# A change to a kernel

A Trainium2 kernel in raw Bass. Each change is traced through the code before it is run; then its result is given, and at the end why.

## The inputs

From the reference program:

~~~python
kernel_name = 'mk_audio_tower_d1_tok_audfeat1024_r4_648c46'
~~~

The reference program's inputs, by name, type and shape:

~~~text
x: float32 [8, 375, 128]
L0_tok_W: float32 [256, 640]
L0_tok_b: float32 [256]
L0_tok_gamma: float32 [256]
L0_tok_beta: float32 [256]
L0_tok_running_mean: float32 [256]
L0_tok_running_var: float32 [256]
L0_attn_attn_W: float32 [256, 768]
L0_attn_attn_b: float32 [768]
L0_attn_out_W: float32 [256, 256]
L0_attn_out_b: float32 [256]
L0_ffn_gate_w: float32 [16, 256]
L0_ffn_w1: float32 [16, 128, 256]
L0_ffn_w3: float32 [16, 128, 256]
L0_ffn_w2: float32 [16, 256, 128]
L0_ffn_sw1: float32 [128, 256]
L0_ffn_sw3: float32 [128, 256]
L0_ffn_sw2: float32 [256, 128]
~~~

## The kernel

This version passes the check below. Parts that the changes do not touch are left out, as marked.

~~~python
from contextlib import ExitStack
import numpy as np
import concourse.bass as bass
from concourse import mybir
B, T_IN, FEAT = 8, 375, 128
CONTEXT = 5
T = T_IN - (CONTEXT - 1)
D = 256
KC = D // 128
NT = -(-T // 128)
TP = NT * 128
ROWS = [min(128, T - 128 * t) for t in range(NT)]
# ... lines 13 to 20 left out
E, HID, TOPK = 16, 128, 4
N_WEIGHTS = 4
NE = E + 1
C_EXPERT, C_WEIGHT, C_PLACE, C_OUTSIDE = D, D + TOPK, D + 2 * TOPK, D + 3 * TOPK
ROW = D + 3 * TOPK + 1
# ... lines 26 to 28 left out
DEEP = 8
SHARED = NT * B
BESIDE = NT * (B - 2)
EARLY = 48
assert EARLY % DEEP == 0 and 128 * EARLY <= (B - 2) * T * TOPK - E * 127
LATE = MAX_TILES - EARLY
SLOTS = SHARED + EARLY + LATE
TIGHT = 24
LAST_ROUTE = TIGHT + 1
SENDS_AT = LAST_ROUTE + 9
ORDER = [("shared", n) for n in range(BESIDE)] + [("expert", n) for n in range(EARLY + LATE)]
for n in range(BESIDE, SHARED):
    ORDER.insert(SENDS_AT + 6 + 4 * (n - BESIDE), ("shared", n))
EXPERT_SLOTS = [j for j in range(SLOTS) if ORDER[j][0] == "expert"]
# ... lines 43 to 48 stand in the diff
BF16 = mybir.dt.bfloat16
U32 = mybir.dt.uint32
I32 = mybir.dt.int32
ALU = mybir.AluOpType
ACT = mybir.ActivationFunctionType
AX = mybir.AxisListType
WORK = ([("tb", 0, "T"), ("conv", 0, "F"), ("tb", 1, "T"), ("rt", 0, "R"), ("conv", 1, "F"), ("rt", 1, "R"), ("conv", 2, "F"), ("tb", 2, "T"),
         ("onorm", 0, "E"), ("lg", 0, "R")]
        + [("n1t", t, "F") for t in range(NT)] + [("mt", 0, "M"), ("onorm", 1, "E"), ("qk", 0, "F"), ("qk", 1, "F"), ("rk", 0, "R"), ("onorm", 2, "E"), ("qk", 2, "F"),
           ("qk", 3, "F"), ("onorm", 3, "E"), ("v", 0, "F"), ("ot", 0, "E"), ("ot", 1, "E"), ("mt", 1, "M")]
        + [("out", t, "E") for t in range(NT)] + [("v", 1, "F"), ("v", 2, "F")])
PER_BATCH = {"conv": NT, "n1t": NT, "qk": 4, "v": NT, "onorm": GROUPS, "ot": KC, "mt": 2, "out": NT,
             "rt": KC, "lg": 1, "rk": 1, "tb": 3}
AHEAD = {"F": 2, "M": 1, "E": 0, "R": -1, "T": 1 - B}
def stages(s):
    return {"F": s + 2 < B, "M": 0 <= s + 1 < B, "E": 0 <= s < B, "R": 0 <= s - 1 < B, "T": s == B - 1}
def work_plan():
    plan, held = {}, [None, None]
    for s in range(-2, B):
        n = sum(stages(s)[stage] for _, _, stage in WORK) % 2
        for name, k, stage in WORK:
            if stages(s)[stage]:
                i = n % 2 if s < B - 1 else 0
                was = held[i]
                plan[s, name, k] = (i, was and (was[0], was[1], was[2] - s))
                held[i] = (name, k, s + AHEAD[stage])
                n += 1
    return plan, held[1]
PLAN, SECOND_BANK = work_plan()
def experts_before(j):
    return sum(i < j for i in EXPERT_SLOTS)
def sends_before(j):
    return sum(i < j and i % DEEP == j % DEEP for i in EXPERT_SLOTS)
def build(nc, xT_d, convw_d, vec_d, cols_d, qkb_d, wqkv_d, wo_d, gate_d, w13_d, w2_d, out_d):
    with ExitStack() as ctx:
        def sb(name, shape, dt=F32):
            return ctx.enter_context(nc.sbuf_tensor(name, shape, dt))
        def ps(name):
            return ctx.enter_context(nc.psum_tensor(name, [128, 2, 512], F32))
        def sem(name):
# ... lines 89 to 95 stand in the diff
        bn_shift = sb("bn_shift", [128, D])
        neg_half = sb("neg_half", [128, 1])
        cols = sb("cols", [128, 2, KC])
        var_col, vb_col = cols[:, 0, :], cols[:, 1, :]
        qkb = sb("qkb", [128, 2, KC])
        wo = sb("wo", [128, KC, D])
        gate = sb("gate", [128, KC, E])
        ident = sb("ident", [128, 128])
        ident_bf = sb("ident_bf", [128, 128], BF16)
        mask_bf = sb("mask_bf", [128, 2, 128], BF16)
        iota_e = sb("iota_e", [128, E])
        stats = sb("stats", [128, NT, 6])
        mv = sb("mv", [128, NT, 2])
        rstd = sb("rstd", [128, NT])
# ... lines 110 to 122 left out
        n2s = [sb(f"n2_{p}", [128, NT, ROW]) for p in range(2)]
        tri_bf = sb("tri_bf", [128, 128], BF16)
        ones_bf = sb("ones_bf", [128, 128], BF16)
        padding = sb("padding", [128, ROW])
# ... lines 127 to 151 left out
        factor = sb("factor", [128, DEEP, 2])
        place_i = sb("place_i", [128, DEEP], I32)
# ... lines 154 to 178 left out
        n1T = sbe("n1T", [128, KC, TP])
        qkp = sbe("qkp", [128, 2, PARTS, KC, T], BF16)
        r1 = sbe("r1", [128, 2, T])
        Qs, Ks = [], []
        for p in range(2):
            Qs.append(sbe(f"Qs{p}", [XROWS, H, TP], BF16))
            Ks.append(sbe(f"Ks{p}", [XROWS, H, TP], BF16))
        P = sbe("P", [128, 8, 2, T])
        early.close()
        w13 = sb("w13", [128, KC, NE, 2 * HID])
        silu = sb("silu", [128, 2, HID])
        hidden = sb("hidden", [128, 2, HID])
        hiddenT = sb("hiddenT", [128, 2, 128])
        rows = sb("rows", [128, DEEP, ROW])
# ... lines 193 to 200 stand in the diff
        v_const, fold_ready, bias_ready, convw_in, pads_ready, var_in, deviation_ready, scale_ready, ones_in = sem("v_const"), sem("fold_ready"), sem("bias_ready"), sem("convw_in"), sem("pads_ready"), sem("var_in"), sem("deviation_ready"), sem("scale_ready"), sem("ones_in")
        dve_const, x_in = sem("dve_const"), sem("x_in")
        route_const, route_init = sem("route_const"), sem("route_init")
        conv_ready, conv_chain, bn_ready, h_ready = sem("conv_ready"), sem("conv_chain"), sem("bn_ready"), sem("h_ready")
        ln_chain, rstd_ready, n1_ready = sem("ln_chain"), sem("rstd_ready"), sem("n1_ready")
        n1t_ready, qk_ready, p1_ready = sem("n1t_ready"), sem("qk_ready"), sem("p1_ready")
        p2_done, parts_ready = sem("p2_done"), sem("parts_ready")
        qk_stored = [sem(f"qk_stored{i}") for i in range(2)]
        stack_in = [sem(f"stack_in{i}") for i in range(2)]
        v_mm_ready = sem("v_mm_ready")
        mxa_ready, mxb_ready, mxa_done, mxb_done = sem("mxa_ready"), sem("mxb_ready"), sem("mxa_done"), sem("mxb_done")
        nm_chain, nmt_ready, = sem("nm_chain"), sem("nmt_ready")
        nmax_in = [sem(f"nmax_in{i}") for i in range(2)]
        ex_ready, exp_done, masked = sem("ex_ready"), sem("exp_done"), sem("masked")
        pv_ready, raw_ready, rawt_ready, rden_ready = sem("pv_ready"), sem("raw_ready"), sem("rawt_ready"), sem("rden_ready")
        ott_ready, out_ready = sem("ott_ready"), sem("out_ready")
        ln2_chain, rstd2_ready, n2_ready, shared_sent = sem("ln2_chain"), sem("rstd2_ready"), sem("n2_ready"), sem("shared_sent")
        resid_ready, waited = sem("resid_ready"), sem("waited")
# ... lines 219 to 225 stand in the diff
        rows_no_ready, last_ready, slots_ready = sem("rows_no_ready"), sem("last_ready"), sem("slots_ready")
        rows_in = [sem(f"rows_in{u}") for u in range(DEEP)]
        result_sent = [sem(f"result_sent{u}") for u in range(DEEP)]
        rowt_ready, rowT_copied, hid_ready, silu_ready = sem("rowt_ready"), sem("rowT_copied"), sem("hid_ready"), sem("silu_ready")
# ... lines 230 to 236 stand in the diff
            if not isinstance(value, int) or value > 0:
                eng.wait_ge(s, value)
        def wait_apart(eng, s, value):
            wait(eng, s, value)
            if not isinstance(value, int):
                eng.sem_inc(waited, 1)
        def out_parts(n):
            return sum(16 * (2 if ROWS[m % NT] % 16 else 1) for m in range(n % SUMMED, n, SUMMED))
        def plan(s, name, k):
            return PLAN[s if isinstance(s, int) else 1, name, k]
        def route_place(s, name, k):
            return mx[:, 1, :] if s == B else work[:, plan(s, name, k)[0], :]
        def rowT_place(j):
            return work[:, 1 if j < TIGHT else j % 2, 0:D]
# ... lines 251 to 267 left out
        def _(sp):
# ... lines 269 to 275 left out
            def step(s, p, F, M, X, R):
# ... lines 277 to 285 left out
                for half in range(2):
# ... lines 287 to 289 left out
                            sp.dma_start(Qs[1 - p][SROWS + i:SROWS + i + 1, half * HH:(half + 1) * HH, 0:T],
                                         nmT[i * HH:(i + 1) * HH, 0:T]).then_inc(nmax_in[half], 16)
                    if F:
                        wait_apart(sp, parts_ready, 4 * f + 2 * half + 2)
                        wait_apart(sp, stack_in[half], 16 * 12 * f)
                        sp.dma_start(qk_scratch[half].rearrange("q a p t -> p q a t"),
                                     qkp[:, :, :, half, :]).then_inc(qk_stored[half], 16)
                        if X:
                            wait_apart(sp, ex_ready, H * s + (half + 1) * HH)
                        wait_apart(sp, qk_stored[half], 16 * (f + 1))
                        for qk, (stack, part) in enumerate(((Qs, Q_PART), (Ks, K_PART))):
                            for c in range(len(part)):
                                sp.dma_start(stack[p][HS * c:HS * (c + 1), half * HH:(half + 1) * HH, 0:T],
                                             qk_scratch[half, qk, part[c]].rearrange("(h d) t -> d h t", d=HS)
# ... lines 304 to 309 stand in the diff
                sp.wait_ge(n2_ready, NT * (b + 1))
                for t in range(NT):
                    row = 128 * (NT * b + t)
# ... lines 313 to 319 stand in the diff
            sp.wait_ge(pad_sent, 16)
            sp.wait_ge(shared_sent, 16 * BESIDE)
            sp.wait_ge(ex_ready, H * (B - 1))
            sp.wait_ge(masked, H * (B - 1))
            def load_slot(j):
                kind, n = ORDER[j]
                u = j % DEEP
                if j >= DEEP:
                    sp.wait_ge(rowt_ready, j - DEEP + 1)
                    wait(sp, place_ready, experts_before(j - DEEP + 1))
                if kind == "shared":
                    sp.dma_start(rows[:, u, 0:D], expert_rows[128 * n:128 * (n + 1), 0:D]).then_inc(rows_in[u], 16)
                    return
                if n % DEEP == 0:
                    many = min(DEEP, EARLY + LATE - n)
                    sp.load(slot_regs[0:many], slot_row_i[0:1, n:n + many])
                row = sp.snap(slot_regs[n % DEEP], min_val=0, max_val=NE * REGION)
                sp.dma_start(rows[:, u, :], expert_rows[bass.ds(row, 128)]).then_inc(rows_in[u], 16)
            def pad_region(e):
                row = sp.snap(region_regs[e], min_val=0, max_val=NE * REGION)
                sp.dma_start(expert_rows[bass.ds(row, 128)], padding[:]).then_inc(pad_sent, 16)
            first_pad = LAST_ROUTE + 2 * DEEP + 4
            for j in range(SLOTS):
                if j == DEEP:
                    store_rows(B - 2)
                if ORDER[j] == ("expert", 0):
                    sp.wait_ge(table_ready, 2)
                    sp.wait_ge(rows_sent, 16 * NT * TOPK * (B - 2))
                if j == LAST_ROUTE + DEEP:
                    store_rows(B - 1)
                if j == first_pad:
                    sp.wait_ge(counted, 1)
                    sp.load(region_regs, next_row_i[0:1, 1:NE])
                if first_pad <= j < first_pad + E // 2:
                    pad_region(2 * (j - first_pad))
                    pad_region(2 * (j - first_pad) + 1)
                if ORDER[j] == ("shared", BESIDE):
                    sp.wait_ge(shared_sent, 16 * SHARED)
                if ORDER[j] == ("expert", EARLY):
                    sp.wait_ge(table_ready, 4)
                    sp.wait_ge(pad_sent, 16 * (E + 1))
                    sp.wait_ge(late_sent, 16 * NT * TOPK * 2)
                load_slot(j)
            for u in range(DEEP):
                sp.wait_ge(result_sent[u], 16 * sends_before(SLOTS + (u - SLOTS) % DEEP))
# ... lines 365 to 377 stand in the diff
        @block.tensor
        def _(pe):
            pe.wait_ge(convw_in, 16)
            pe.wait_ge(pool_const, 4)
            pe.wait_ge(deviation_ready, 1)
            for c in range(KC):
                mm = pe.matmul(pv[:, 0, 128 * c:128 * (c + 1)], var_col[:, c:c + 1].to_broadcast([128, 128]), ident[:],
                               start=True, stop=True)
            mm.then_inc(scale_ready, 1)
            pe.wait_ge(dve_const, 1)
            def route_bank(s, name, k):
                if s == B:
                    if name == "rt" and k == 0:
                        pe.wait_ge(hiddenT_copied, TIGHT)
# ... lines 392 to 396 left out
                was = plan(s, name, k)[1]
                pe.wait_ge(evac[was[0]], PER_BATCH[was[0]] * (s + was[2]) + was[1] + 1)
                return route_place(s, name, k)
            def transpose_n2(s, p, c):
                w = route_bank(s, "rt", c)
                pe.wait_ge(n2_ready, NT * s)
                for t in range(NT):
                    mm = pe.transpose(w[:, 128 * t:128 * t + ROWS[t]], n2s[1 - p][0:ROWS[t], t, 128 * c:128 * (c + 1)],
                                      ident[0:ROWS[t], 0:ROWS[t]])
# ... lines 406 to 414 left out
            def ranks(s):
# ... lines 416 to 418 left out
                for t in range(NT + 1):
                    for before in range(min(t, NT - 1) + 1):
                        rows_before = tri_bf if before == t else ones_bf
                        last = before == min(t, NT - 1)
                        mm = pe.matmul(w[:, E * t:E * (t + 1)], rows_before[0:ROWS[before], :],
                                       chosen[0:ROWS[before], before, :], start=(before == 0), stop=last)
                mm.then_inc(ranks_ready, 1)
            def step(s, p, F, M, X, R):
                f, m = s + 2, s + 1
                def bank(name, k):
                    b, was = plan(s, name, k)
                    if was is not None:
                        wait(pe, evac[was[0]], PER_BATCH[was[0]] * (s + was[2]) + was[1] + 1)
# ... lines 432 to 476 left out
                def conv(t):
# ... lines 478 to 480 left out
                    for c in range(CONTEXT):
                        mm = pe.matmul(w[0:ROWS[t], 0:D], xT[:, 128 * t + c:128 * t + c + ROWS[t]], convw[:, c, :],
                                       start=(c == 0), stop=(c == CONTEXT - 1))
                    mm.then_inc(conv_ready, 1)
                def transpose_n1(t):
                    w = bank("n1t", t)
                    pe.wait_ge(n1_ready, NT * f + t + 1)
                    for c in range(KC):
                        mm = pe.transpose(w[:, 128 * c:128 * c + ROWS[t]], n1[0:ROWS[t], t, 128 * c:128 * (c + 1)],
                                          ident[0:ROWS[t], 0:ROWS[t]])
# ... lines 491 to 503 left out
                def project_v(t):
                    w = bank("v", t)
                    for c in range(KC):
                        mm = pe.matmul(w[0:ROWS[t], 0:D], n1T[:, c, 128 * t:128 * t + ROWS[t]], wqkv[:, c, 2, :],
# ... lines 508 to 523 left out
                def project_out(t):
# ... lines 525 to 527 left out
                    for c in range(KC):
                        mm = pe.matmul(w[0:ROWS[t], 0:D], oT[:, c, 128 * t:128 * t + ROWS[t]], wo[:, c, :],
                                       start=(c == 0), stop=(c == KC - 1))
                    mm.then_inc(out_ready, 1)
                def fold_bias():
                    pe.wait_ge(const_in, 16 * N_WEIGHTS)
                    pe.wait_ge(dve_const, 2)
                    for c in range(KC):
                        mm = pe.matmul(pv[:, 0, 0:D], vb_col[:, c:c + 1].to_broadcast([128, 128]), wo[:, c, :],
# ... lines 537 to 609 left out
            def slots_table(k, late):
                w = table_place(k, late)
                if not late:
                    was = plan(B - 1, "tb", k)[1]
                    pe.wait_ge(evac[was[0]], PER_BATCH[was[0]] * (B - 1 + was[2]) + was[1] + 1)
# ... lines 615 to 630 left out
            expert_regs = [pe.alloc_register(f"expert{u}") for u in range(2 * DEEP)]
            expert = {}
            def transpose_rows(j):
                u = j % DEEP
                pe.wait_ge(rows_in[u], 16 * (j // DEEP + 1))
# ... lines 636 to 646 left out
                for c in range(KC):
                    mm = pe.transpose(rowT_place(j)[:, 128 * c:128 * (c + 1)], rows[:, u, 128 * c:128 * (c + 1)], ident[:])
                mm.then_inc(rowt_ready, 1)
            def hidden_units(j):
                kind, n = ORDER[j]
                if kind == "expert" and n % DEEP == 0:
                    many, first = min(DEEP, EARLY + LATE - n), n % (2 * DEEP)
# ... lines 654 to 659 left out
                for c in range(KC):
                    mm = pe.matmul(hid_place(j), rowsT[:, j % 2, 128 * c:128 * (c + 1)],
                                   w13[:, c, bass.ds(expert[n], 1), :].rearrange("p a h -> p (a h)") if kind == "expert" else w13[:, c, 0, :],
# ... lines 663 to 668 left out
            def expert_out(j):
                kind, n = ORDER[j]
                pe.wait_ge(hiddenT_copied, j + 1)
                wait(pe, y_scaled, j + 1 - before(j))
                pe.matmul(y_place(j), hiddenT[:, j % 2, :],
                          w2[:, bass.ds(expert[n], 1), :].rearrange("p a d -> p (a d)") if kind == "expert" else w2[:, 0, :],
# ... lines 675 to 699 left out
        def _(act):
# ... lines 701 to 706 left out
            def step(s, p, F, M, X, R):
# ... lines 708 to 718 left out
                def copy_n1T(t):
                    act.wait_ge(n1t_ready, NT * f + t + 1)
                    w = bank("n1t", t).rearrange("p (c n) -> p c n", n=128)
                    nc.scalar.activation(n1T[:, :, 128 * t:128 * t + ROWS[t]], w[:, 0:KC, 0:ROWS[t]],
# ... lines 723 to 735 left out
                def values(t):
# ... lines 737 to 741 left out
                    r = ROWS[t]
# ... lines 743 to 752 left out
                if F:
                    wait_apart(act, conv_ready, NT * f)
                    act.dma_start(xT[:], xT_d[bass.ds(f, 1)].rearrange("a p t -> (a p) t")).then_inc(x_in, 16)
# ... lines 756 to 834 left out
            for n in range(B * NT):
                b, t = n // NT, n % NT
                act.wait_ge(total_ready, n + 1)
                row, even = T * b + 128 * t, ROWS[t] // 16 * 16
                act.dma_start(out_d[row:row + even], total[0:even, n % SUMMED, :]).then_inc(out_sent[n % SUMMED], 16)
                if even < ROWS[t]:
                    act.dma_start(out_d[row + even:row + ROWS[t]],
                                  total[even:ROWS[t], n % SUMMED, :]).then_inc(out_sent[n % SUMMED], 16)
        @block.vector
        def _(dve):
# ... lines 845 to 852 left out
            dve.wait_ge(vec_in, 16)
            nc.vector.tensor_tensor(bn_scale[:], gamma, pv[:, 0, 0:D], ALU.mult).then_inc(dve_const, 1)
            dve.wait_ge(dve_const, 2)
            nc.vector.tensor_tensor(bn_shift[:], mean, bn_scale[:], ALU.mult).then_inc(dve_const, 1)
            dve.wait_ge(dve_const, 3)
            nc.vector.tensor_tensor(bn_shift[:], beta, bn_shift[:], ALU.subtract).then_inc(dve_const, 1)
            nc.vector.memset(oT_raw[:, :, T:TP], 1.0)
            nc.vector.memset(n2T[:, :, T:TP], 0.0)
            for p in range(2):
                nc.vector.memset(V[p][:], 0.0).then_inc(dve_const, 1)
            dve.wait_ge(dve_const, 6)
            for p in range(2):
                nc.vector.memset(V[p][:, :, :, HS:HS + 1], 1.0).then_inc(v_const, 1)
            dve.wait_ge(route_init, 10)
# ... lines 867 to 873 stand in the diff
            def route_top(s, p):
                wait_apart(dve, evac["lg"], s)
                for t in range(NT):
                    last = nc.vector.max(top8[:, t, :], logit[:, t, :])
                last.then_inc(rt_chain, 1)
            def route_index(s, p):
                wait_apart(dve, rt_chain, ROUTE_OPS * (s - 1) + 2)
                for t in range(NT):
                    last = nc.vector.max_index(idx8[:, t, :], top8[:, t, :], logit[:, t, :])
                last.then_inc(rt_chain, 1)
                nc.vector.tensor_tensor(e4[:], top8[:, :, 0:TOPK], top8[:, :, 0:1].to_broadcast([128, NT, TOPK]),
                                        ALU.subtract).then_inc(margin_ready, 1)
            def route_onehot(s, p):
                after(s, 3)
                nc.vector.tensor_copy(idxf[:], idx8[:, :, 0:TOPK]).then_inc(rt_chain, 1)
                nc.vector.tensor_copy(n2s[1 - p][:, :, C_EXPERT:C_EXPERT + TOPK], idx8[:, :, 0:TOPK]).then_inc(rt_chain, 1)
                after(s, 5)
                nc.vector.tensor_tensor(onehot[:], iota_e[:].unsqueeze(1).to_broadcast([128, NT * TOPK, E]),
                                        idxf[:].rearrange("p t k -> p (t k)").unsqueeze(2).to_broadcast([128, NT * TOPK, E]),
                                        ALU.is_equal).then_inc(rt_chain, 1)
            def route_chosen(s, p):
                after(s, 6)
                nc.vector.tensor_reduce(position[:], onehot[:].rearrange("p (t k) e -> p t e k", k=TOPK),
                                        AX.X, ALU.add).then_inc(rt_chain, 1)
                after(s, 7)
                nc.vector.tensor_copy(chosen[:], position[:]).then_inc(chosen_ready, 1)
            def route_weights(s, p):
                dve.wait_ge(e4_ready, s)
                nc.vector.tensor_reduce(esum[:], e4[:], AX.X, ALU.add).then_inc(rt_chain, 1)
# ... lines 903 to 905 left out
                nc.vector.tensor_tensor(n2s[1 - p][:, :, C_WEIGHT:C_WEIGHT + TOPK], e4[:], esum[:].unsqueeze(2).to_broadcast([128, NT, TOPK]),
                                        ALU.mult).then_inc(rt_chain, 1)
            def route_positions(s, p):
# ... lines 909 to 911 left out
                nc.vector.tensor_tensor(position[:], w[:, 0:NT * E].rearrange("p (t e) -> p t e", t=NT),
                                        next_row[:, 1:NE].unsqueeze(1).to_broadcast([128, NT, E]), ALU.add).then_inc(rt_chain, 1)
                after(s, 11)
                nc.vector.tensor_tensor(next_row[:, 1:NE], next_row[:, 1:NE], w[:, NT * E:(NT + 1) * E],
                                        ALU.add).then_inc(evac["rk"], 1)
                nc.vector.tensor_tensor(picked[:].rearrange("p (t k) e -> p t k e", k=TOPK),
                                        onehot[:].rearrange("p (t k) e -> p t k e", k=TOPK),
                                        position[:].unsqueeze(2).to_broadcast([128, NT, TOPK, E]), ALU.mult).then_inc(rt_chain, 1)
                after(s, 12)
                nc.vector.tensor_reduce(row_f[:], picked[:], AX.X, ALU.add).then_inc(rt_chain, 1)
                after(s, 13)
                wait(dve, rows_sent, 16 * NT * TOPK * min(s - 1, B - 2))
                if s == B:
                    dve.wait_ge(late_sent, 16 * NT * TOPK)
                wait(dve, shared_sent, 16 * NT * (s - 1))
                nc.vector.tensor_copy(row_i[:], row_f[:]).then_inc(position_ready, 1)
            def step(s, p, F, M, X, R):
# ... lines 929 to 937 left out
                def conv_evac(t):
                    n = NT * f + t
                    dve.wait_ge(conv_ready, n + 1)
                    nc.vector.tensor_tensor(u1[0:ROWS[t], t % 2, :], bank("conv", t)[0:ROWS[t], 0:D], conv_b[0:ROWS[t]],
                                            ALU.add).then_inc(evac["conv"], 1)
                    dve.wait_ge(evac["conv"], n + 1)
                    wait(dve, h_ready, n - 1)
                    nc.vector.scalar_tensor_tensor(out=u2[0:ROWS[t], t % 2, :], in0=u1[0:ROWS[t], t % 2, :], scalar=0.0,
                                                   in1=bn_scale[0:ROWS[t]], op0=ALU.max, op1=ALU.mult).then_inc(bn_ready, 1)
                def ln1_stats(t):
                    n = NT * f + t
                    wait_apart(dve, h_ready, n + 1)
                    nc.vector.bn_stats(stats[0:ROWS[t], t, :], hcur[0:ROWS[t], t, :]).then_inc(ln_chain, 1)
                    wait_apart(dve, ln_chain, 3 * n + 1)
                    nc.vector.bn_aggr(mv[0:ROWS[t], t, :], stats[0:ROWS[t], t, :]).then_inc(ln_chain, 1)
                    dve.wait_ge(ln_chain, 3 * n + 2)
                    nc.vector.tensor_scalar(mv[0:ROWS[t], t, 1:2], mv[0:ROWS[t], t, 1:2], EPS, None, ALU.add).then_inc(ln_chain, 1)
                def ln1_norm(t):
                    n = NT * f + t
                    dve.wait_ge(rstd_ready, n + 1)
                    nc.vector.tensor_scalar(n1[0:ROWS[t], t, :], hcur[0:ROWS[t], t, :], mv[0:ROWS[t], t, 0:1],
                                            rstd[0:ROWS[t], t:t + 1], ALU.subtract, ALU.mult).then_inc(n1_ready, 1)
                def residue(u):
# ... lines 961 to 963 left out
                    nc.vector.scalar_tensor_tensor(out=r1[:, u % 2, :], in0=bank("qk", u)[:, 0:T], scalar=qkb[:, qk, half:half + 1],
                                                   in1=qkp[:, qk, 0, half, :], op0=ALU.add, op1=ALU.subtract
# ... lines 966 to 979 left out
                def normalise(g):
# ... lines 981 to 986 left out
                    nc.vector.tensor_tensor(
                        o[:, :, 64 * g:64 * (g + 1)].rearrange("p t (j d) -> p t j d", j=4), w[:, :, :, 0:HS],
                        rden[:].unsqueeze(3).to_broadcast([128, NT, 4, HS]), ALU.mult).then_inc(evac["onorm"], 1)
                def residual(t):
                    r, n = ROWS[t], NT * s + t
                    row = resid[0:r, bass.ds(n, 1), :].rearrange("p a d -> p (a d)")
                    dve.wait_ge(out_ready, n + 1)
                    nc.vector.tensor_tensor(row, bank("out", t)[0:r, 0:D], row, ALU.add).then_inc(evac["out"], 1)
# ... lines 995 to 999 left out
                    nc.vector.tensor_scalar(mv2[0:r, t, 1:2], mv2[0:r, t, 1:2], EPS, None, ALU.add).then_inc(ln2_chain, 1)
                def ln2_norm(t):
                    r, n = ROWS[t], NT * s + t
                    dve.wait_ge(rstd2_ready, n + 1)
                    nc.vector.tensor_scalar(n2s[p][0:r, t, 0:D], resid[0:r, bass.ds(n, 1), :].rearrange("p a d -> p (a d)"),
# ... lines 1005 to 1007 left out
                for h in range(H):
                    if beside and h in (0, 2, 4):
                        slots_table(h // 2, 0)
                    if F and not M and h == 7:
                        dve.wait_ge(fold_ready, 1)
                        nc.vector.tensor_tensor(out_b, out_b, pv[:, 0, 0:D], ALU.add).then_inc(bias_ready, 1)
# ... lines 1014 to 1074 left out
            def slots_table(k, late):
                many, first = (LATE, EARLY) if late else (EARLY, 0)
                n, w = 9 * late, table_place(k, late)
                if k == 0:
# ... lines 1079 to 1084 left out
                    nc.vector.tensor_reduce(tiles[:], needs[:], AX.X, ALU.add).then_inc(tb_chain, 1)
# ... lines 1086 to 1090 left out
                    nc.vector.tensor_scalar(step_row[:], tiles[:].to_broadcast([NE, 128]), -128.0, float(REGION),
                                            ALU.mult, ALU.add).then_inc(tb_chain, 1)
                elif k == 1:
# ... lines 1094 to 1103 left out
                    if not late:
                        nc.vector.tensor_scalar(ends[:, 0:1], first_slot[:], float(EARLY), None, ALU.min).then_inc(tb_chain, 1)
                        nc.vector.tensor_scalar(ends[:, 1:2], last_slot[:], float(EARLY), None, ALU.min).then_inc(tb_chain, 1)
# ... lines 1107 to 1109 left out
                        nc.vector.tensor_scalar(done_rows[:], done[:].to_broadcast([NE, 128]), 128.0, None, ALU.mult).then_inc(tb_chain, 1)
                else:
                    dve.wait_ge(slots_ready, late + 1)
                    nc.vector.tensor_scalar(slot_expert_i[:, first:first + many], w[0:1, 0:many], float(NE - 1), None,
                                            ALU.min).then_inc(table_ready, 1)
                    nc.vector.tensor_scalar(slot_pick[:, first:first + many], w[:, 0:many], -1.0, None, ALU.add).then_inc(tb_chain, 1)
                    nc.vector.tensor_tensor(slot_row[:, 0:many], w[0:1, 64:64 + many], slot_offset[:, 0:many], ALU.add).then_inc(evac["tb"], 1)
                    dve.wait_ge(evac["tb"], 3 * late + 3)
                    nc.vector.tensor_scalar(slot_row_i[:, first:first + many], slot_row[:, 0:many], float(NE * REGION), None, ALU.min).then_inc(table_ready, 1)
# ... lines 1119 to 1122 left out
            def gated(j):
# ... lines 1124 to 1129 left out
                nc.vector.scalar_tensor_tensor(out=silu[:, j % 2, :], in0=silu[:, j % 2, :], scalar=1.0, in1=hid_place(j)[:, 0:HID],
                                               op0=ALU.add, op1=ALU.mult).then_inc(gate_chain, 1)
                dve.wait_ge(gate_chain, j + 1)
                nc.vector.scalar_tensor_tensor(out=hidden[:, j % 2, :], in0=silu[:, j % 2, :], scalar=0.5,
                                               in1=hid_place(j)[:, HID:2 * HID], op0=ALU.mult, op1=ALU.mult).then_inc(hidden_ready, 1)
            def places(j):
                u, n, x = j % DEEP, experts_before(j), ORDER[j][1]
                dve.wait_ge(rows_in[u], 16 * (j // DEEP + 1))
                wait(dve, place_chain, 2 * n)
                nc.vector.scalar_tensor_tensor(
                    out=hits[:], in0=rows[:, u, C_EXPERT:C_EXPERT + TOPK].unsqueeze(1).to_broadcast([128, 2, TOPK]),
                    scalar=slot_pick[:, x:x + 1], in1=rows[:, u, C_WEIGHT:C_WEIGHT + 2 * TOPK].rearrange("p (a k) -> p a k", a=2),
                    op0=ALU.is_equal, op1=ALU.mult).then_inc(place_chain, 1)
                dve.wait_ge(place_chain, 2 * n + 1)
                wait(dve, result_sent[u], 16 * sends_before(j))
                nc.vector.tensor_reduce(factor[:, u, :], hits[:], AX.X, ALU.add).then_inc(place_chain, 1)
                dve.wait_ge(place_chain, 2 * n + 2)
                nc.vector.tensor_tensor(place_i[:, u:u + 1], factor[:, u, 1:2], rows[:, u, C_OUTSIDE:C_OUTSIDE + 1],
                                        ALU.add).then_inc(place_ready, 1)
            def scale(j):
                kind, n = ORDER[j]
                dve.wait_ge(y_ready, j + 1)
                if kind == "shared":
                    r = ROWS[n % NT]
                    nc.vector.tensor_tensor(resid[0:r, n, :], y_place(j)[0:r], resid[0:r, n, :], ALU.add).then_inc(y_scaled, 1)
                    return
                nc.vector.tensor_scalar(scaled[:, j % DEEP, :], y_place(j), factor[:, j % DEEP, 0:1], None, ALU.mult).then_inc(y_scaled, 1)
            def slot(j):
                if j >= 1:
                    copy_hiddenT(j - 1)
                gated(j)
                if j >= 2:
                    scale(j - 2)
                if j + 1 < SLOTS and ORDER[j + 1][0] == "expert":
                    places(j + 1)
            steps(dve, step)
# ... lines 1166 to 1170 left out
                if n == 4:
                    route_top(B, 0)
                    route_index(B, 0)
                if n == 5:
                    route_onehot(B, 0)
                    route_chosen(B, 0)
                if n == 6:
                    route_weights(B, 0)
                if n == 7:
                    route_positions(B, 0)
                    dve.wait_ge(evac["rk"], B)
                    nc.vector.tensor_copy(next_row_i[:], next_row[0:1, :]).then_inc(counted, 1)
                if n in (8, 10, 12):
                    slots_table((n - 8) // 2, 1)
# ... lines 1185 to 1208 stand in the diff
            nc.gpsimd.memset(mask_bf[:], 0.0).then_inc(pool_const, 1)
            pool.wait_ge(pool_const, 2)
            nc.gpsimd.affine_select(out=ident[:], in_=ident[:], pattern=[[-1, 128]], compare_op=ALU.not_equal, fill=1.0,
                                    base=0, channel_multiplier=1).then_inc(pool_const, 1)
            nc.gpsimd.affine_select(out=mask_bf[:], in_=mask_bf[:], pattern=[[0, 2], [-1, 128]], compare_op=ALU.is_ge,
                                    fill=NEG, base=0, channel_multiplier=1).then_inc(pool_const, 1)
            nc.gpsimd.iota(iota_e[:], pattern=[[1, E]], base=0, channel_multiplier=0,
                           allow_small_or_imprecise_dtypes=True).then_inc(pool_const, 1)
            nc.gpsimd.memset(neg_half[:], -0.5).then_inc(pool_const, 1)
            pool.wait_ge(var_in, 16)
            nc.gpsimd.tensor_scalar(var_col, var_col, EPS, None, ALU.add).then_inc(pool_const, 1)
            pool.wait_ge(pool_const, 7)
            nc.gpsimd.tensor_tensor(var_col, var_col, neg_half[:].to_broadcast([128, KC]), ALU.pow).then_inc(deviation_ready, 1)
            nc.gpsimd.memset(tri_bf[:], 1.0).then_inc(route_const, 1)
            nc.gpsimd.memset(ones_bf[:], 1.0).then_inc(route_const, 1)
            pool.wait_ge(route_const, 1)
            nc.gpsimd.affine_select(out=tri_bf[:], in_=tri_bf[:], pattern=[[1, 128]], compare_op=ALU.is_gt,
                                    fill=0.0, base=0, channel_multiplier=-1).then_inc(route_const, 1)
# ... lines 1227 to 1239 stand in the diff
                nc.gpsimd.iota(dst, pattern=pattern, base=0, channel_multiplier=per_partition,
                               allow_small_or_imprecise_dtypes=True).then_inc(route_init, 1)
            nc.gpsimd.iota(filled_start[:], pattern=[[0, 1]], base=127, channel_multiplier=REGION,
                           allow_small_or_imprecise_dtypes=True)
            nc.gpsimd.memset(ones_f[:], 1.0).then_inc(route_init, 1)
            pool.wait_ge(route_init, 9)
            nc.gpsimd.tensor_scalar(up_to[:], up_to[:], 0.0, None, ALU.is_ge).then_inc(route_init, 1)
            pool.wait_ge(dve_const, 4)
            def send(n2, n, sent):
                t = n // TOPK
                nc.gpsimd.indirect_dma_start(
                    out=expert_rows, out_offset=bass.IndirectOffsetOnAxis(ap=row_i[0:ROWS[t], n:n + 1], axis=0),
                    in_=n2[0:ROWS[t], t, :], in_offset=None).then_inc(sent, 16)
            def step(s, p, F, M, X, R):
                f = s + 2
                def mask(h):
                    wait_apart(pool, exp_done, H * s + h + 1)
                    blocks = P[:, h % 8, :, 0:128]
                    nc.gpsimd.affine_select(out=blocks, in_=blocks, pattern=[[0, 2], [1, 128]], compare_op=ALU.is_ge,
                                            fill=0.0, base=0, channel_multiplier=-1)
                    block = P[:, h % 8, 1, T - 128:T]
                    nc.gpsimd.affine_select(out=block, in_=block, pattern=[[1, 128]], compare_op=ALU.is_ge,
                                            fill=0.0, base=0, channel_multiplier=-1).then_inc(masked, 1)
                def shift(t):
                    r, n = ROWS[t], NT * f + t
                    pool.wait_ge(bn_ready, n + 1)
                    nc.gpsimd.tensor_tensor(hcur[0:r, t, :], u2[0:r, t % 2, :], bn_shift[0:r], ALU.add).then_inc(h_ready, 1)
                    if M:
                        add_bias(t)
                def add_bias(t):
                    r, n = ROWS[t], NT * f + t
                    pool.wait_ge(h_ready, n + 1)
                    nc.gpsimd.tensor_tensor(resid[0:r, bass.ds(n, 1), :].rearrange("p a d -> p (a d)"), hcur[0:r, t, :],
                                            out_b[0:r], ALU.add).then_inc(resid_ready, 1)
                def inverse_deviation(t, chain, moments, out, n, ready):
                    pool.wait_ge(chain, 3 * n + 3)
                    nc.gpsimd.tensor_tensor(out[0:ROWS[t], t:t + 1], moments[0:ROWS[t], t, 1:2], neg_half[0:ROWS[t]],
# ... lines 1277 to 1284 left out
                if late:
                    wait_apart(pool, position_ready, s - 1)
                for h in range(H):
                    if X:
                        mask(h)
                    if late and h < NT * TOPK:
                        send(n2s[p], h, rows_sent)
# ... lines 1292 to 1298 left out
                    parts(2)
                    parts(3)
                if F and not M:
                    pool.wait_ge(bias_ready, 1)
                    for t in range(NT):
                        add_bias(t)
                    pool.wait_ge(resid_ready, NT)
                if now:
                    wait_apart(pool, position_ready, s)
                    for n in range(2 * TOPK):
                        send(n2s[1 - p], n, late_sent)
                if X:
                    for t in range(NT):
                        inverse_deviation(t, ln2_chain, mv2, rstd2, NT * s + t, rstd2_ready)
                if now:
# ... lines 1314 to 1327 stand in the diff
                    send(n2s[1], (j - SENDS_AT) // 2, late_sent)
            for n in range(B * NT):
                r = ROWS[n % NT]
                pool.wait_ge(choice_ready, n + 1)
                if n >= SUMMED:
                    pool.wait_ge(out_sent[n % SUMMED], out_parts(n))
                nc.gpsimd.tensor_tensor(total[0:r, n % SUMMED, :], choice_sum[0:r, n % SUMMED, :], resid[0:r, n, :],
                                        ALU.add).then_inc(total_ready, 1)
def kernel(x, L0_tok_W, L0_tok_b, L0_tok_gamma, L0_tok_beta, L0_tok_running_mean, L0_tok_running_var,
           L0_attn_attn_W, L0_attn_attn_b, L0_attn_out_W, L0_attn_out_b,
           L0_ffn_gate_w, L0_ffn_w1, L0_ffn_w3, L0_ffn_w2, L0_ffn_sw1, L0_ffn_sw3, L0_ffn_sw2):
    import concourse.bacc as _bacc
    from concourse.bass_utils import run_bass_kernel_spmd as _run
    qkv_w = np.asarray(L0_attn_attn_W).reshape(D, H, 3, HS)
# ... lines 1342 to 1360 left out
    args = [nc.dram_tensor(n, a.shape, F32, kind="ExternalInput").ap() for n, a in arrays.items()]
    out = nc.dram_tensor("out", (B * T, D), F32, kind="ExternalOutput").ap()
    build(nc, *args, out)
    r = _run(nc, [arrays], core_ids=[0])
    return r.results[0]["out"].reshape(B, T, D)
~~~

## The check

Each version is built for the chip and then run in the instruction-level simulator with its race detector on. The run must end, and the outputs must be finite and agree with the reference within bounds. A version can fail by a data race, a semaphore race, a deadlock, NaN or inf, wrong values, a read of memory that it has not written, or a refusal by the build. The simulator fills memory that was never written with NaN and refuses most reads of bytes that still belong to an earlier tile.

## Change 1, to the kernel above

~~~diff
--- before.py
+++ after.py
@@ -43,6 +43,10 @@
 EPS = 1e-5
 NEG = -1.0e30
 ROUTE_OPS = 13
+SUMS = 2
+ZEROS = 6
+SUM_ROWS = 128 * 4 * ZEROS + 128
+assert 128 * 4 * ZEROS >= B * T + 128 - ROWS[-1] and SUM_ROWS >= B * T + 128
 GATHERED, SUMMED = 8, 6
 VW = 32
 F32 = mybir.dt.float32
@@ -89,7 +93,7 @@
             return ctx.enter_context(nc.semaphore(name))
         qk_scratch = nc.dram_tensor("qk_scratch", (2, 2, PARTS, 128, T), BF16, kind="Internal").ap()
         expert_rows = nc.dram_tensor("expert_rows", (NE * REGION + 128, ROW), F32, kind="Internal").ap()
-        results = nc.dram_tensor("results", (TOPK * (B * T + 128 - ROWS[-1]), D), F32, kind="Internal").ap()
+        results = [nc.dram_tensor(f"results{a}", (SUM_ROWS, D), F32, kind="Internal").ap() for a in range(SUMS)]
         vec = sb("vec", [128, 6, D])
         conv_b, gamma, beta, mean, var, out_b = [vec[:, i, :] for i in range(6)]
         bn_scale = sb("bn_scale", [128, D])
@@ -193,8 +197,7 @@
         rowsT = sb("rowsT", [128, 2, D])
         scaled = sb("scaled", [128, DEEP, D])
         total = sb("total", [128, SUMMED, D])
-        yc = sb("yc", [128, GATHERED, TOPK, D])
-        pair_sum = sb("pair_sum", [128, 2, 2, D])
+        yc = sb("yc", [128, GATHERED, SUMS, D])
         choice_sum = sb("choice_sum", [128, SUMMED, D])
         work, ex, mx, pv = ps("work"), ps("ex"), ps("mx"), ps("pv")
         const_in, vec_in, pool_const, prep = sem("const_in"), sem("vec_in"), sem("pool_const"), sem("prep")
@@ -219,7 +222,7 @@
         w_in = sem("w_in")
         n2t_ready, logits_ready, ranks_ready = sem("n2t_ready"), sem("logits_ready"), sem("ranks_ready")
         rt_chain, chosen_ready, margin_ready, e4_ready = sem("rt_chain"), sem("chosen_ready"), sem("margin_ready"), sem("e4_ready")
-        position_ready, rows_sent, late_sent, pad_const, pad_sent, tail_sent = sem("position_ready"), sem("rows_sent"), sem("late_sent"), sem("pad_const"), sem("pad_sent"), sem("tail_sent")
+        position_ready, rows_sent, late_sent, pad_const, pad_sent, zeros_sent = sem("position_ready"), sem("rows_sent"), sem("late_sent"), sem("pad_const"), sem("pad_sent"), sem("zeros_sent")
         tb_chain, counted, table_ready = sem("tb_chain"), sem("counted"), sem("table_ready")
         gate_chain = sem("gate_chain")
         tiles_ready, past_ready = sem("tiles_ready"), sem("past_ready")
@@ -230,7 +233,7 @@
         hidden_ready, hiddent_ready, hiddenT_copied = sem("hidden_ready"), sem("hiddent_ready"), sem("hiddenT_copied")
         y_ready, y_scaled, place_chain, place_ready = sem("y_ready"), sem("y_scaled"), sem("place_chain"), sem("place_ready")
         yc_in = [sem(f"yc_in{i}") for i in range(GATHERED)]
-        pair_ready, choice_ready, total_ready = sem("pair_ready"), sem("choice_ready"), sem("total_ready")
+        choice_ready, total_ready = sem("choice_ready"), sem("total_ready")
         out_sent = [sem(f"out_sent{i}") for i in range(SUMMED)]
         evac = {name: sem(f"{name}_evacuated") for name in PER_BATCH}
         def wait(eng, s, value):
@@ -304,6 +307,10 @@
                                              ).then_inc(stack_in[half], 16)
                 if s == 0:
                     sp.dma_start(w2[:], w2_d).then_inc(w_in, 16)
+                if 1 <= s <= ZEROS:
+                    for a in range(SUMS):
+                        sp.dma_start(results[a][512 * (s - 1):512 * s].rearrange("(p k) d -> p k d", k=4),
+                                     padding[:, 0:D].unsqueeze(1).to_broadcast([128, 4, D])).then_inc(zeros_sent, 16)
                 if R and s < B - 1:
                     store_rows(s - 1)
             def store_rows(b):
@@ -313,7 +320,6 @@
                     sp.dma_start(expert_rows[row:row + 128, 0:D], n2s[b % 2][:, t, 0:D]).then_inc(shared_sent, 16)
             sp.wait_ge(pad_const, 5)
             sp.dma_start(expert_rows[NE * REGION:NE * REGION + 128], padding[:]).then_inc(pad_sent, 16)
-            sp.dma_start(results[TOPK * B * T:], padding[0:TOPK * (128 - ROWS[-1]), 0:D]).then_inc(tail_sent, 16)
             steps(sp, step)
             slot_regs = [sp.alloc_register(f"row{u}") for u in range(DEEP)]
             region_regs = [sp.alloc_register(f"region{e}") for e in range(E)]
@@ -365,13 +371,11 @@
             def load(n):
                 b, t = n // NT, n % NT
                 i = n % GATHERED
-                sp.dma_start(yc[:, i].rearrange("p k d -> p (k d)"),
-                             results[TOPK * (T * b + 128 * t):TOPK * (T * b + 128 * (t + 1))]
-                             .rearrange("(p k) d -> p (k d)", k=TOPK)).then_inc(yc_in[i], 16)
-            sp.wait_ge(tail_sent, 16)
+                for a in range(SUMS):
+                    sp.dma_start(yc[:, i, a, :], results[a][T * b + 128 * t:T * b + 128 * (t + 1)]).then_inc(yc_in[i], 16)
             for n in range(B * NT):
                 if n >= GATHERED:
-                    sp.wait_ge(pair_ready, n - GATHERED + 1)
+                    sp.wait_ge(choice_ready, n - GATHERED + 1)
                 load(n)
             for i in range(SUMMED):
                 sp.wait_ge(out_sent[i], out_parts(B * NT + i))
@@ -867,7 +871,7 @@
             def after(s, k):
                 dve.wait_ge(rt_chain, ROUTE_OPS * (s - 1) + k)
             def route_logits(s, p):
-                nc.vector.tensor_scalar(n2s[1 - p][:, :, C_PLACE:C_PLACE + TOPK], n2s[1 - p][:, :, C_PLACE:C_PLACE + TOPK], float(2 * TOPK * T), None,
+                nc.vector.tensor_scalar(n2s[1 - p][:, :, C_PLACE:C_PLACE + TOPK], n2s[1 - p][:, :, C_PLACE:C_PLACE + TOPK], float(2 * T), None,
                                         ALU.add).then_inc(rt_chain, 1)
                 dve.wait_ge(logits_ready, s)
                 nc.vector.tensor_copy(logit[:].rearrange("p t e -> p (t e)"), route_place(s, "lg", 0)[:, 0:NT * E]).then_inc(evac["lg"], 1)
@@ -1185,24 +1189,12 @@
             copy_hiddenT(SLOTS - 1)
             scale(SLOTS - 2)
             scale(SLOTS - 1)
-            def pairs(n):
+            for n in range(B * NT):
                 r, i = ROWS[n % NT], n % GATHERED
-                dve.wait_ge(yc_in[i], 16 * (n // GATHERED + 1))
-                nc.vector.tensor_tensor(pair_sum[0:r, n % 2], yc[0:r, i, 0:2], yc[0:r, i, 2:4], ALU.add).then_inc(pair_ready, 1)
-            def choices(n):
-                r = ROWS[n % NT]
-                dve.wait_ge(pair_ready, n + 1)
+                dve.wait_ge(yc_in[i], 16 * SUMS * (n // GATHERED + 1))
                 if n >= SUMMED:
                     dve.wait_ge(total_ready, n - SUMMED + 1)
-                nc.vector.tensor_tensor(choice_sum[0:r, n % SUMMED, :], pair_sum[0:r, n % 2, 0], pair_sum[0:r, n % 2, 1],
-                                        ALU.add).then_inc(choice_ready, 1)
-            for n in range(B * NT):
-                if n >= 2:
-                    dve.wait_ge(choice_ready, n - 1)
-                pairs(n)
-                if n:
-                    choices(n - 1)
-            choices(B * NT - 1)
+                nc.vector.tensor_tensor(choice_sum[0:r, n % SUMMED, :], yc[0:r, i, 0], yc[0:r, i, 1], ALU.add).then_inc(choice_ready, 1)
         @block.gpsimd
         def _(pool):
             nc.gpsimd.memset(ident[:], 0.0).then_inc(pool_const, 1)
@@ -1227,13 +1219,14 @@
             nc.gpsimd.memset(padding[:], 0.0).then_inc(pad_const, 1)
             pool.wait_ge(pad_const, 1)
             nc.gpsimd.memset(padding[:, C_EXPERT:C_EXPERT + TOPK], -2.0).then_inc(pad_const, 1)
-            nc.gpsimd.memset(padding[:, C_OUTSIDE:C_OUTSIDE + 1], float(B * T * TOPK)).then_inc(pad_const, 1)
+            nc.gpsimd.iota(padding[:, C_OUTSIDE:C_OUTSIDE + 1], pattern=[[0, 1]], base=B * T, channel_multiplier=1,
+                           allow_small_or_imprecise_dtypes=True).then_inc(pad_const, 1)
             nc.gpsimd.memset(n2s[0][:], 0.0).then_inc(pad_const, 1)
             nc.gpsimd.memset(n2s[1][:], 0.0).then_inc(pad_const, 1)
             pool.wait_ge(pad_const, 5)
             for p, n2 in enumerate(n2s):
-                nc.gpsimd.iota(n2[:, :, C_PLACE:C_PLACE + TOPK], pattern=[[TOPK * 128, NT], [1, TOPK]], base=TOPK * T * (p - 2),
-                               channel_multiplier=TOPK, allow_small_or_imprecise_dtypes=True).then_inc(route_init, 1)
+                nc.gpsimd.iota(n2[:, :, C_PLACE:C_PLACE + TOPK], pattern=[[128, NT], [0, TOPK]], base=T * (p - 2),
+                               channel_multiplier=1, allow_small_or_imprecise_dtypes=True).then_inc(route_init, 1)
             for dst, pattern, per_partition in (
                     (slot_no[:], [[1, LATE]], 0), (slot_offset[:], [[128, LATE]], 0), (tile_start[:], [[128, TILES_OF_ONE]], 0),
                     (region_start[:], [[0, 1]], REGION), (next_row[:], [[REGION, NE]], 0), (up_to[:], [[1, NE]], -1)):
@@ -1314,14 +1307,18 @@
                     for n in range(2 * TOPK, NT * TOPK):
                         send(n2s[1 - p], n, late_sent)
             steps(pool, step)
+            pool.wait_ge(zeros_sent, 16 * SUMS * ZEROS)
             for j in range(EXPERT_SLOTS[0], SLOTS):
                 u = j % DEEP
                 if ORDER[j][0] == "expert":
+                    x = ORDER[j][1]
+                    if x >= SUMS:
+                        was = EXPERT_SLOTS[x - SUMS]
+                        pool.wait_ge(result_sent[was % DEEP], 16 * (sends_before(was) + 1))
                     pool.wait_ge(y_scaled, j + 1)
                     nc.gpsimd.indirect_dma_start(
-                        out=results, out_offset=bass.IndirectOffsetOnAxis(ap=place_i[:, u:u + 1], axis=0),
-                        in_=scaled[:, u, :], in_offset=None, bounds_check=B * T * TOPK - 1, oob_is_err=False
-                    ).then_inc(result_sent[u], 16)
+                        out=results[x % SUMS], out_offset=bass.IndirectOffsetOnAxis(ap=place_i[:, u:u + 1], axis=0),
+                        in_=scaled[:, u, :], in_offset=None, compute_op=ALU.add).then_inc(result_sent[u], 16)
                 if j == SENDS_AT:
                     pool.wait_ge(position_ready, B)
                 if j >= SENDS_AT and (j - SENDS_AT) % 2 == 0 and (j - SENDS_AT) // 2 < NT * TOPK:
~~~

### Trace

1. The diff in order.
 - Constants: SUMS=2, ZEROS=6, SUM_ROWS=128·4·6+128=3200, plus an assert.
 - `results` becomes two DRAM tensors of (3200, D).
 - `yc` shrinks from TOPK to SUMS planes, and `pair_sum` and `pair_ready` go.
 - `tail_sent` becomes `zeros_sent`.
 - SP zeroes 512 rows per buffer in steps 1 to 6. The tail write goes.
 - The final `load` issues two DMAs per n and waits on `choice_ready`.
 - The place increment is 2T instead of 2·TOPK·T.
 - The final DVE loop does one add per n.
 - Padding C_OUTSIDE becomes an iota from B·T, and the place iota has base T(p-2).
 - The Pool send waits for the send two experts earlier, picks buffer `x % SUMS`, adds with `compute_op=ALU.add`, and loses `bounds_check`.

2. Numbers. T=375-4=371, NT=3, ROWS=[128,128,115], B·T=2968. The assert reads 3072 >= 2968+128-115=2981 and 3200 >= 3096; both hold.

3. Place columns. Is the token row right? Parity 0 starts at T(0-2)+128t+partition, and each use adds 2T=742. Batch 0 gets 0+128t+q, batch 1 gets -371+742=371, batch 2 gets 742, batch 7 gets 7·371=2597. All TOPK columns hold the same row because of `[0, TOPK]`. The largest sent row is 2597+256+114=2967. The values are exact in fp32.

4. Uniqueness within one accumulating DMA. The Trainium skill's DMA page says a repeated destination in one scatter-add loses addends. The loaded tile holds rows of one expert's region, and a token picks an expert once, so real rows differ. Padding rows carry 2968+q with q the row inside the 128-row padding block, so these differ too and never equal a real row. This closes for duplicates.

5. Order between accumulating DMAs. The same page warns that overlapping accumulates lose writes unless the earlier semaphore is awaited. Expert x waits `result_sent[was % DEEP]` at `16 * (sends_before(was) + 1)` with was the slot of x-2. For x=0 and 1 there is no wait, and they go to buffers 0 and 1. For x=2 the wait covers x=0's DMA in buffer 0; a middle x=50 covers x=48; the last expert covers its own predecessor in its buffer. By induction each buffer sees one accumulate at a time. Could another increment satisfy that wait? The next send on the same u is issued later on Pool, and its DVE `places` waits `result_sent[u]` at `16 * sends_before(j)`, so each semaphore carries one DMA at a time.

6. Zeroing. SP issues 2 DMAs in each of s=1..6, so 12·16=192, and Pool waits `16 * SUMS * ZEROS`=192, the full total. The source `padding[:, 0:D]` was memset, and SP waits `pad_const` at 5 first: memset, expert memset, iota, two n2s memsets make 5. The destination `(p k) d` with k=4 covers rows 512(s-1) to 512s, in all 0 to 3071. The body of `steps` is left out; `n2s[b % 2]` and `s < B - 1` in the same function show s handled as a Python integer there. SP's zeroing does not depend on Pool's tail, so no cycle appears.

7. Final reads. SP waits every `result_sent[u]` total, then `load(n)` reads rows up to 2597+384=2981, below 3072. The two loads give 32 per slot and DVE waits `16 * SUMS * (n // GATHERED + 1)`: n=0 at 32, n=8 at 64, n=23 at 96. Reload of slot 0 at n=8 waits `choice_ready` 1, after DVE read it. `choice_sum` reuse at n=6 waits `total_ready` 1. The removed pair waits guarded only `pair_sum`, which is gone.

8. Operand rules. The indirect add is issued from GpSimd, where the skill places accumulate during DMA; both sides are F32. Padding indices reach 2968+127=3095 < 3200, so dropping the bounds check leaves no access outside the tensor. `yc` shrinks, so space does not grow.

9. Who writes every row that the scatter touches? An accumulate reads its destination first. The zeroing stops at row 3071, but padding places reach 3095. Rows 3072 to 3095 belong to padding rows with q >= 104. No printed line writes these 24 rows of either buffer before a scatter reaches them. The old code skipped padding rows through `bounds_check=B * T * TOPK - 1`, so this read is new.

10. Do such padding rows occur? An unused slot has its row clamped by `float(NE * REGION), None, ALU.min`, and loads the whole padding block: q from 0 to 127, which includes 104 to 127. An expert's last tile with r real rows takes q=0..127-r, so r <= 23 also reaches q=104. The MAX_TILES definition is left out, so the number of unused slots cannot be formed. Sixteen experts each end in a partial tile, so some tile with 23 rows or fewer is likely by itself. Padding gives hits 0, factor 0, and place exactly C_OUTSIDE.

11. Is the read harmless? The addend is zero and the final loads stop at 2981, so the outputs would stay right. Yet the destination there is never-written memory, NaN in this simulator, and the add reads it and stores NaN. The earlier code wrote its results tail although the tail only lands in partitions that DVE never uses. That fits a check that acts on the read itself, without proving that an accumulate's destination is examined.

12. Weighing. Place arithmetic, ordering, semaphores and final reads all close. The standing fault is the scatter-add onto rows 3072 to 3095, beyond the zeroed 3072. The forecast is a refused read of never-written memory at a late padded slot; the main doubt is whether the simulator checks the accumulate's destination. If it does not, the version passes.

Verdict before the run: it reads memory that it has not written, or goes out of bounds (chance of passing: 39 in 100).

### Result

The version passed the check. It also gave the right result on a Trainium2 chip.

## Why change 1 passed

A near version failed with a data race:

~~~text
RaceCondition: Single-core race (core 0)
READ(results) without proper synchronization with prior op WRITE(results) that updates result_sent3 to 128, but this READ only waited on result_sent3 >= 112. Both are SDMA packets (numbered per (queue, engine) ring, over the whole run, in the order their producers registered them): prior is packet #147 on SWDGE queue 0 (qPoolDynamic) engine 9; current is packet #148 on SWDGE queue 0 (qPoolDynamic) engine 11: different SDMA engines of one queue, and nothing but a waited semaphore orders packets across engines. Remedy: wait the earlier DMA's semaphore before issuing the later one, or keep every  [cut]
[cut]
~~~

From that version to this one (the hunks that bear on the fault; 6 others are left out):

~~~diff
--- before.py
+++ after.py
@@ -45,7 +45,7 @@
 ROUTE_OPS = 13
 SUMS = 2
-ZEROS = 12
-SUM_ROWS = 128 * 4 * ZEROS
-assert SUM_ROWS >= SUMS * B * T + 128 + SUMS
+ZEROS = 6
+SUM_ROWS = 128 * 4 * ZEROS + 128
+assert 128 * 4 * ZEROS >= B * T + 128 - ROWS[-1] and SUM_ROWS >= B * T + 128
 GATHERED, SUMMED = 8, 6
 VW = 32
@@ -94,5 +94,5 @@
         qk_scratch = nc.dram_tensor("qk_scratch", (2, 2, PARTS, 128, T), BF16, kind="Internal").ap()
         expert_rows = nc.dram_tensor("expert_rows", (NE * REGION + 128, ROW), F32, kind="Internal").ap()
-        results = nc.dram_tensor("results", (SUM_ROWS, D), F32, kind="Internal").ap()
+        results = [nc.dram_tensor(f"results{a}", (SUM_ROWS, D), F32, kind="Internal").ap() for a in range(SUMS)]
         vec = sb("vec", [128, 6, D])
         conv_b, gamma, beta, mean, var, out_b = [vec[:, i, :] for i in range(6)]
@@ -1150,7 +1149,6 @@
                 nc.vector.tensor_reduce(factor[:, u, :], hits[:], AX.X, ALU.add).then_inc(place_chain, 1)
                 dve.wait_ge(place_chain, 2 * n + 2)
-                nc.vector.scalar_tensor_tensor(out=place_i[:, u:u + 1], in0=factor[:, u, 1:2], scalar=float(n % SUMS),
-                                               in1=rows[:, u, C_OUTSIDE:C_OUTSIDE + 1], op0=ALU.add,
-                                               op1=ALU.add).then_inc(place_ready, 1)
+                nc.vector.tensor_tensor(place_i[:, u:u + 1], factor[:, u, 1:2], rows[:, u, C_OUTSIDE:C_OUTSIDE + 1],
+                                        ALU.add).then_inc(place_ready, 1)
             def scale(j):
                 kind, n = ORDER[j]
@@ -1222,5 +1220,5 @@
             pool.wait_ge(pad_const, 1)
             nc.gpsimd.memset(padding[:, C_EXPERT:C_EXPERT + TOPK], -2.0).then_inc(pad_const, 1)
-            nc.gpsimd.iota(padding[:, C_OUTSIDE:C_OUTSIDE + 1], pattern=[[0, 1]], base=SUMS * B * T, channel_multiplier=1,
+            nc.gpsimd.iota(padding[:, C_OUTSIDE:C_OUTSIDE + 1], pattern=[[0, 1]], base=B * T, channel_multiplier=1,
                            allow_small_or_imprecise_dtypes=True).then_inc(pad_const, 1)
             nc.gpsimd.memset(n2s[0][:], 0.0).then_inc(pad_const, 1)
@@ -1320,5 +1318,5 @@
                     pool.wait_ge(y_scaled, j + 1)
                     nc.gpsimd.indirect_dma_start(
-                        out=results, out_offset=bass.IndirectOffsetOnAxis(ap=place_i[:, u:u + 1], axis=0),
+                        out=results[x % SUMS], out_offset=bass.IndirectOffsetOnAxis(ap=place_i[:, u:u + 1], axis=0),
                         in_=scaled[:, u, :], in_offset=None, compute_op=ALU.add).then_inc(result_sent[u], 16)
                 if j == SENDS_AT:
~~~

The riskiest place is two scatter-adds in flight at once. Pool waits only for expert x-2, by `was = EXPERT_SLOTS[x - SUMS]`, so neighbours x-1 and x may overlap in time. The line that keeps this safe is `out=results[x % SUMS]`: neighbours go to different tensors, and each tensor's own chain is serialised by the wait on `result_sent[was % DEEP]`.

The near version used one `results` with interleaved rows, adding `float(n % SUMS)` to the place. Real rows of neighbours then differ, but padding does not: its places were 5936+q for even experts and 5937+q for odd ones, so full padding blocks share 127 rows. The message reports one scatter-add's read of `results` against an earlier one's write that raises `result_sent3` to 128, with only 112 awaited. The pair is likely two neighbouring experts; the message names neither, nor whether the checker compared rows or the whole tensor. Separate tensors remove the conflict under either reading.

The deciding rule is in the Trainium skill's DMA page: an accumulate reads its destination and writes it later, so another access to those bytes must await its semaphore. The message applies the same rule. This version also gave the right result on a chip; the near version on a chip: not run.

The trace in hindsight. Step 12 went wrong. Step 9 counted correctly that zeroing ends at row 3071 while padding places reach 3095. Step 12 then made "the scatter-add onto rows 3072 to 3095" the standing fault, assuming that the simulator refuses an accumulate's read of such a destination. The run reported nothing there; whether those rows were reached, or the checker ignores that read, the result does not say.

The printed code separates the two needs: `128 * 4 * ZEROS >= B * T + 128 - ROWS[-1]` zeroes the 2981 rows that are loaded, and `SUM_ROWS >= B * T + 128` only gives the 3096 places room. Step 11 had already found that nothing loads rows past 2981, so no output can take that data.

Step 5 closed the real risk correctly, but no step noted that every padded scatter shares places 2968+q, so the split into two tensors carries that order. The passing version still leaves rows 3072 to 3095 unzeroed.

To carry over. When scatter-adds are allowed two in flight, check the padding rows as well as the real ones for overlap between neighbours. Weigh an unzeroed destination row by whether anything later loads it, and keep doubt about the checker in the forecast.
